# A change to a kernel

A Trainium2 kernel in raw Bass. Each change is traced through the code before it is run; then its result is given, and at the end why.

## The inputs

From the reference program:

~~~python
kernel_name = 'mk_gnn_preln_d2_gnn_r64_0bffca'
_drawn_inputs = setup_inputs
def setup_inputs(seed: int=0):
    np.random.seed(seed)
    _w = jnp.asarray
    def _rec_inputs():
        import jax
        import jax.numpy as jnp
        _gk = jax.random.key(seed)
        x = -0.0002117 + 1 * jax.random.normal(jax.random.fold_in(_gk, 1), (100000, 256), jnp.float32)
        src = jax.random.randint(jax.random.fold_in(_gk, 2), (25000,), 0, 100000, jnp.int32)
        dst = jax.random.randint(jax.random.fold_in(_gk, 3), (25000,), 0, 100000, jnp.int32)
        _o = jnp.argsort(dst, stable=True)
        src = src[_o]
        dst = dst[_o]
        edge_weight = jax.random.uniform(jax.random.fold_in(_gk, 14), (25000,), jnp.float32, 0.0, 1)
        return (x, src, dst, edge_weight)
    x, src, dst, edge_weight = _rec_inputs()
    def _L0_gnn_setup():
        import jax, jax.numpy as jnp
        import numpy as np
        N = 100000
        E = 50000
        D = 256
        key = jax.random.key(seed)
        ks = jax.random.split(key, 6)
        x = jax.random.normal(ks[0], (N, D), dtype=jnp.float32)
        row = jax.random.randint(ks[1], (E,), 0, N, dtype=jnp.int32)
        col = jax.random.randint(ks[2], (E,), 0, N, dtype=jnp.int32)
        values = jax.random.uniform(ks[3], (E,), dtype=jnp.float32)
        out_norm = jax.random.uniform(ks[4], (N, 1), dtype=jnp.float32)
        in_norm = jax.random.uniform(ks[5], (N, 1), dtype=jnp.float32)
        return {'x': x, 'row': row, 'col': col, 'values': values, 'out_norm': out_norm, 'in_norm': in_norm}
    _L0_gnn_all = _L0_gnn_setup()
    _L0_gnn_in = {k: v for k, v in _L0_gnn_all.items() if k in ()}
    del _L0_gnn_all
    def _L1_gnn_setup():
        import jax, jax.numpy as jnp
        import numpy as np
        N_NODES = 256
        D_FEAT = 256
        N_EDGES = 4096
        HIDDEN = 512
        D_OUT = 256
        key = jax.random.key(seed)
        ks = jax.random.split(key, 5)
        x = jax.random.normal(ks[0], (N_NODES, D_FEAT), dtype=jnp.float32)
        W1 = jax.random.normal(ks[1], (2 * D_FEAT, HIDDEN), dtype=jnp.float32) * (1.0 / np.sqrt(2 * D_FEAT))
        b1 = jnp.zeros((HIDDEN,), dtype=jnp.float32)
        W2 = jax.random.normal(ks[2], (HIDDEN, D_OUT), dtype=jnp.float32) * (1.0 / np.sqrt(HIDDEN))
        b2 = jnp.zeros((D_OUT,), dtype=jnp.float32)
        nn_index = jax.random.randint(ks[3], (2, N_EDGES), 0, N_NODES, dtype=jnp.int64)
        return {'x': x, 'W1': W1, 'b1': b1, 'W2': W2, 'b2': b2, 'nn_index': nn_index, 'k': 16}
    _L1_gnn_all = _L1_gnn_setup()
    _L1_gnn_in = {k: v for k, v in _L1_gnn_all.items() if k in ('W1', 'b1', 'W2', 'b2')}
    del _L1_gnn_all
    return {'x': x, 'src': src, 'dst': dst, 'edge_weight': edge_weight, 'L1_gnn_W1': _L1_gnn_in['W1'], 'L1_gnn_b1': _L1_gnn_in['b1'], 'L1_gnn_W2': _L1_gnn_in['W2'], 'L1_gnn_b2': _L1_gnn_in['b2']}
def setup_inputs(seed=0):
    import zlib
    import numpy as np
    out = dict(_drawn_inputs(seed))
    spreads = {'L1_gnn_b1': (0.0, 0.1), 'L1_gnn_b2': (0.0, 0.1)}
    factors = {}
    for name, (base, spread) in spreads.items():
        noise = np.random.default_rng([zlib.crc32(name.encode()), seed]).standard_normal(out[name].shape)
        drawn = base * np.exp(spread * noise) if base else spread * noise
        out[name] = jnp.asarray(drawn.astype(out[name].dtype))
    for name, factor in factors.items():
        out[name] = (out[name] * factor).astype(out[name].dtype)
    return out
~~~

## The kernel

This version passes the check below. Parts that the changes do not touch are left out, as marked.

~~~python
import concourse.bass as bass
from concourse import mybir
from contextlib import ExitStack
def gnn_preln_two_layers(nc, x, src, dst, edge_weight, w1, b1, w2, b2, out):
    fp32 = mybir.dt.float32
    fp32r = mybir.dt.float32r
    bf16 = mybir.dt.bfloat16
    fp16 = mybir.dt.float16
    i32 = mybir.dt.int32
    ALU = mybir.AluOpType
    ACT = mybir.ActivationFunctionType
    AX = mybir.AxisListType
    P = 128
    N, D = x.shape
# ... lines 15 to 17 left out
    T = E // EP
    assert EP * T == E
    W = 4
    NB = T // W
    HALF = NB // 2
    G = 2
    ROWS = out.shape[0]
    SPARE = N
    PADKEY = N + W * P
    LO = 128
    C = (PADKEY + P - 1) // LO // P + 1
    KF = 2 * D // P
    KD = D // P
    KH = HID // P
    CW = D + W
    EPS = 1e-5
    BULK = 400
    FLIGHT = 8
    x_flat = x.rearrange("n d -> (n d)").rearrange("(c a w) -> c a w", c=BULK, a=16)
    x1_d = nc.dram_tensor("x1", (ROWS, D), fp32).ap()
    x1_head = x1_d[0:N, :].rearrange("n d -> (n d)").rearrange("(c a w) -> c a w", c=BULK, a=16)
    x1_flat = x1_d.rearrange("n d -> (n d)").rearrange("(c a w) -> c a w", c=BULK, a=16)
    out_flat = out.rearrange("n d -> (n d)").rearrange("(c a w) -> c a w", c=BULK, a=16)
    ZR = ROWS - N
# ... lines 42 to 52 stand in the diff
    src_rows = src_rows_d.rearrange("(b j) p -> b (j p)", j=W)
    dst_rows = dst_rows_d.rearrange("(b j) p -> b (j p)", j=W)
    hi_rows = hi_rows_d.rearrange("k (b j) p -> b k (j p)", j=W)
    ctx = ExitStack()
    with ctx:
        def sb(name, shape, dt):
            return ctx.enter_context(nc.sbuf_tensor(name, shape, dt))
        def sem(name):
            return ctx.enter_context(nc.semaphore(name))
        keys = sb("keys", [P, 2, T], i32)
        row_idx = sb("row_idx", [P, T], i32)
        weight = sb("weight", [P, T], fp32)
        K_SRC, K_DST, K_SLO, K_DLO, K_VAL = range(5)
        per_edge = sb("per_edge", [P, NB, 5, W], fp32)
        degree = sb("degree", [P, NB, W], fp32)
        eps_col = sb("eps_col", [P, 1], fp32)
        ident = sb("ident", [P, P], fp32)
        hi_ident = sb("hi_ident", [P, C], fp32)
        lo_iota = sb("lo_iota", [P, LO], fp32)
        later = sb("later", [P, P], fp32)
        later_tile = sb("later_tile", [P, W, W], fp32)
        spare = sb("spare", [P, W], fp32)
        table = sb("table", [P, C, 2, LO], bf16)
        b1_col = sb("b1_col", [P, KH], fp32)
        b2_rows = sb("b2_rows", [P, 2, D], fp32)
        w1_hi = sb("w1_hi", [P, KF, HID], fp32r)
        w1_lo = sb("w1_lo", [P, KF, HID], fp32r)
        w2_hi = sb("w2_hi", [P, KH, D], fp32r)
        w2_lo = sb("w2_lo", [P, KH, D], fp32r)
        waited = sem("waited")
        bulk = [sem(f"bulk{k}") for k in range(FLIGHT)]
        bulk_out = [sem(f"bulk_out{k}") for k in range(FLIGHT)]
        with ExitStack() as stage:
            def sb(name, shape, dt):
                return stage.enter_context(nc.sbuf_tensor(name, shape, dt))
# ... lines 88 to 90 left out
            hi_i = sb("hi_i", [P, 2, T], i32)
            lo_i = sb("lo_i", [P, 2, T], i32)
# ... lines 93 to 96 left out
            w2_f = sb("w2_f", [P, KH, D], fp32)
            wd = sb("wd", [P, KD, HID], fp32)
            b1_f = sb("b1_f", [KH, P], fp32)
            zero_rows = sb("zero_rows", [100, ZR * D // 100], fp32)
            zero_bf = sb("zero_bf", [P, 512], bf16)
            CH = C * P // 2
            count_iota_i = sb("count_iota_i", [P, CH], i32)
            count_iota = sb("count_iota", [P, CH], fp16)
            lo_iota_i = sb("lo_iota_i", [P, LO], i32)
# ... lines 106 to 108 left out
            hi_ident_i = sb("hi_ident_i", [P, C], i32)
            part_i = sb("part_i", [P, W + 1], i32)
# ... lines 111 to 117 left out
            table_i = sb("table_i", [P, C, LO], i32)
            table_r = sb("table_r", [P, C, LO], i32)
# ... lines 120 to 146 left out
            def _(sp):
                sp.wait_ge(padded, 3)
                sp.dma_start(keys[0:EP, 0, :], src.rearrange("(p t) -> p t", t=T)).then_inc(edges_in, 16)
                sp.dma_start(keys[0:EP, 1, :], dst.rearrange("(p t) -> p t", t=T)).then_inc(edges_in, 16)
                sp.dma_start(weight[0:EP, :], edge_weight.rearrange("(p t) -> p t", t=T)).then_inc(edges_in, 16)
                sp.dma_start(w1_f[:], w1.rearrange("(k p) h -> p k h", p=P)).then_inc(weights_in, 16)
                sp.dma_start(w2_f[:], w2.rearrange("(k p) d -> p k d", p=P)).then_inc(weights_in, 16)
                sp.dma_start(b1_f[:], b1.rearrange("(k p) -> k p", p=P)).then_inc(weights_in, 16)
                for a in range(G):
                    sp.dma_start(b2_rows[:, a, :], b2.partition_broadcast(P)).then_inc(weights_in, 16)
                sp.wait_ge(zeroed, 1)
                sp.dma_start(spare_rows, zero_rows[:]).then_inc(rows_out, 16)
                for k in range(FLIGHT):
                    sp.dma_start(x1_head[k], x_flat[k]).then_inc(bulk[k], 16)
                with sp.Fori(1, PREP_ROUNDS) as r:
                    for k in range(FLIGHT):
                        sp.wait_ge(bulk[k], 16 * r)
                        sp.dma_start(x1_head[bass.ds(FLIGHT * r + k, 1)],
                                     x_flat[bass.ds(FLIGHT * r + k, 1)]).then_inc(bulk[k], 16)
            @block.scalar
            def _(act):
# ... lines 168 to 175 left out
                for half, (t0, n) in enumerate(((0, P), (P, T - P))):
                    act.dma_start(src_rows_d[t0:t0 + n, :], rows_f[0:n, 0, half, :]).then_inc(rows_out, 16)
                    act.dma_start(dst_rows_d[t0:t0 + n, :], rows_f[0:n, 1, half, :]).then_inc(rows_out, 16)
                    for key in range(2):
                        act.dma_start(hi_rows_d[key, t0:t0 + n, :],
                                     rows_h[0:n, key, half, :]).then_inc(rows_out, 16)
                act.wait_ge(rows_out, 16 * 9)
            @block.gpsimd
            def _(pool):
                for key in range(2):
                    nc.gpsimd.iota(keys[:, key, :], [[0, T]], base=PADKEY, channel_multiplier=1).then_inc(padded, 1)
# ... lines 187 to 205 left out
            def _(dve):
# ... lines 207 to 221 left out
                nc.vector.tensor_scalar(hi_i[:], keys[:], 7, None, ALU.logical_shift_right)
                nc.vector.tensor_scalar(lo_i[:], keys[:], LO - 1, None, ALU.bitwise_and)
                nc.vector.tensor_copy(keys_f[:], keys[:])
                nc.vector.tensor_scalar(row_idx[:], keys[:, 1, :], float(N - 1), None, ALU.min).then_inc(split_keys, 1)
# ... lines 226 to 234 left out
                nc.vector.scalar_tensor_tensor(hi_in_half[:], upper[:], float(-CH), hi_f[:, 1, :],
                                               ALU.mult, ALU.add).then_inc(split_keys, 1)
                nc.vector.scalar_tensor_tensor(lo_and_half[:].rearrange("p (b j) -> p b j", j=W),
                                               upper[:].rearrange("p (b j) -> p b j", j=W), float(LO),
                                               per_edge[:, :, K_DLO, :], ALU.mult, ALU.add).then_inc(split_keys, 1)
                dve.wait_ge(split_keys, 10)
                with dve.Fori(0, T // RUN) as r:
                    for j in range(RUN):
                        dve.wait_ge(hots_free, RUN * r + j + 1)
                        nc.vector.tensor_scalar(hot_lo[:, j % HOTS, :], count_iota[:, 0:2 * LO],
                                                lo_and_half[:, bass.ds(RUN * r + j, 1)], None, ALU.is_equal)
                        nc.vector.tensor_scalar(hot_hi[:, j % HOTS, :], count_iota[:], hi_in_half[:, bass.ds(RUN * r + j, 1)],
                                                None, ALU.is_equal).then_inc(hots_ready, 1)
                dve.wait_ge(rows_turned, 1)
                for h, n in enumerate((P, T - P)):
                    for key in range(2):
                        at = (2 * h + key) * P
                        nc.vector.tensor_copy(rows_f[0:n, key, h, :], ps_rows[0][0:n, at:at + P])
                        last = nc.vector.tensor_copy(rows_h[0:n, key, h, :], ps_rows[1][0:n, at:at + P])
# ... lines 254 to 271 left out
            def _(pe):
# ... lines 273 to 275 left out
                pe.sem_inc(hots_free, HOTS)
                with pe.Fori(0, T // RUN) as r:
# ... lines 278 to 280 left out
                            last = nc.tensor.matmul(ps_count[h][:, 0:CH], hot_lo[:, j % HOTS, h * LO:(h + 1) * LO],
                                                    hot_hi[:, j % HOTS, :], start=False, stop=False)
                        last.then_inc(hots_free, 1)
                for h in range(2):
                    last = nc.tensor.matmul(ps_count[h][:, 0:CH], zero_bf[:, 0:P], zero_bf[:, 0:CH],
                                            start=False, stop=True)
                last.then_inc(counted, 1)
                pe.wait_ge(idents_made, 1)
                for w, what in enumerate((keys_f, hi_f)):
                    for half, (t0, n) in enumerate(((0, P), (P, T - P))):
                        for key in range(2):
                            at = (2 * half + key) * P
                            last = nc.tensor.transpose(ps_rows[w][0:n, at:at + P], what[:, key, t0:t0 + n], ident[:])
                last.then_inc(rows_turned, 1)
                pe.wait_ge(weights_in, 80)
                nc.tensor.transpose(ps_b1[:, 0:KH], b1_f[:], ident[0:KH, 0:KH]).then_inc(b1_turned, 1)
                pe.wait_ge(copied, 2)
                for c in range(C):
                    last = nc.tensor.transpose(ps_tab[c // 4][:, (c % 4) * P:(c % 4 + 1) * P],
                                               node_count[:, c * P:(c + 1) * P], ident[:])
                last.then_inc(tabled, 1)
        with ExitStack() as stage:
            def sb(name, shape, dt):
# ... lines 304 to 310 stand in the diff
            cols = [sb(f"cols{q}", [P, 5, W], fp32) for q in range(2)]
            moments = sb("moments", [P, W, 6], fp32)
            mean_var = [sb(f"mean_var{q}", [P, W, 2], fp32) for q in range(2)]
            std = sb("std", [P, W], fp32)
            rstd = [sb(f"rstd{q}", [P, W], fp32) for q in range(2)]
            shift = [sb(f"shift{q}", [P, W], fp32) for q in range(2)]
            normed = [sb(f"normed{q}", [P, W, D], fp32) for q in range(2)]
            hot = sb("hot", [P, C, 2, W * P], bf16)
            picked = sb("picked", [P, 2, W, LO], bf16)
            deg = [sb(f"deg{q}", [P, 2, W], fp32) for q in range(2)]
            deg_max = sb("deg_max", [P, W], fp32)
            deg_prod = sb("deg_prod", [P, W], fp32)
            root = sb("root", [P, W], fp32)
            inv_root = sb("inv_root", [P, W], fp32)
            coef = [sb(f"coef{q}", [P, W], fp32) for q in range(2)]
            same = sb("same", [P, W, W * P], fp32r)
            same_later = sb("same_later", [P, W, P], bf16)
            dup_in = [sb(f"dup_in{q}", [P, W], fp32) for q in range(2)]
            msg = sb("msg", [P, W, D], fp32)
# ... lines 330 to 336 stand in the diff
            is_dup = sb("is_dup", [P, W], fp32)
            to_spare = sb("to_spare", [P, W], fp32)
# ... lines 339 to 353 stand in the diff
            rstd_done = sem("rstd_done")
            shift_done = sem("shift_done")
            normed_done = sem("normed_done")
            hot_ready = sem("hot_ready")
            deg_ready = sem("deg_ready")
            cols_ready = sem("cols_ready")
            same_ready = sem("same_ready")
            dup_in_done = sem("dup_in_done")
            deg_picked = sem("deg_picked")
            coef_steps = sem("coef_steps")
            root_done = sem("root_done")
            coef_ready = sem("coef_ready")
            msg_ready = sem("msg_ready")
            hi_ready = sem("hi_ready")
            lo_ready = sem("lo_ready")
# ... lines 369 to 378 stand in the diff
            @block.sync
            def _(sp):
                with sp.Fori(PREP_ROUNDS, ROUNDS) as r:
                    for k in range(FLIGHT):
# ... lines 383 to 456 stand in the diff
            @block.vector
            def _(dve):
                dve.sem_inc(src_row_free, 2)
                def moments_of(b, t, q):
                    dve.wait_ge(rows_in[q], 16 * W * (t + 1))
                    for j in range(W):
                        last = nc.vector.bn_stats(moments[:, j, :], rows[q][:, j, :])
                    last.then_inc(moments_done, 1)
                def mean_var_of(b, t, q):
                    dve.wait_ge(moments_done, b + 1)
                    dve.sem_inc(waited, 1)
                    for j in range(W):
                        last = nc.vector.bn_aggr(mean_var[q][:, j, :], moments[:, j, :])
                    last.then_inc(var_done, 1)
                def hots_of(b, t, q):
                    dve.wait_ge(hi_row_in[q], 16 * (t + 1))
                    dve.wait_ge(deg_ready, b + 1)
                    for c in range(C):
                        last = nc.vector.tensor_scalar(hot[:, c, :, :], hi_row[q][:], hi_ident[:, c:c + 1],
                                                       None, ALU.is_equal)
                    last.then_inc(hot_ready, 1)
                def scales_of(b, t, q):
                    dve.wait_ge(std_done, b + 1)
# ... lines 480 to 483 left out
                def degrees_of(b, t, q):
# ... lines 485 to 495 left out
                    nc.vector.tensor_copy(degree[:, bass.ds(b, 1), :], deg[q][:, 1, :])
# ... lines 497 to 519 left out
                def low_of(b, t, q):
                    dve.wait_ge(hi_ready, b + 1)
                    nc.vector.tensor_tensor(msg_lo[:], msg[:], msg_hi[:, :, 0:D].bitcast(fp32), ALU.subtract)\
                        .then_inc(lo_ready, 1)
                def dup_tiles_of(b, q):
                    dve.wait_ge(in_ring, b + 1)
                    nc.vector.tensor_tensor(dup_tile[:], sums_ring[:, bass.ds(b % RING0, 1), :, D:CW]
# ... lines 527 to 529 left out
                def dup_sum_of(b):
                    dve.wait_ge(idx_steps, 6 * b + 1)
                    nc.vector.tensor_reduce(dup[:], dup_tile[:], AX.X, ALU.add).then_inc(idx_steps, 1)
                def dup_all_of(b, q):
                    dve.wait_ge(idx_steps, 6 * b + 2)
                    nc.vector.tensor_tensor(dup_all[:], dup[:], dup_in[q][:], ALU.add).then_inc(idx_steps, 1)
# ... lines 536 to 541 left out
                def target_of(b, q):
                    dve.wait_ge(idx_steps, 6 * b + 5)
                    nc.vector.tensor_tensor(scatter_f[:], move[:], cols[q][:, K_SRC, :], ALU.add).then_inc(idx_steps, 1)
                def keep_target(b):
                    dve.wait_ge(idx_steps, 6 * b + 6)
                    dve.sem_inc(waited, 1)
                    nc.vector.tensor_copy(targets_all[:, bass.ds(b, 1), :], scatter_f[:]).then_inc(idx_ready, 1)
                def columns_of(b, t, q):
                    nc.vector.tensor_copy(cols[q][:], per_edge[:, bass.ds(b, 1), :, :]).then_inc(cols_ready, 1)
                def step(b, t, q, first=False, last=False):
# ... lines 552 to 582 left out
                    dve.sem_inc(src_row_free, 1)
# ... lines 584 to 592 left out
                with dve.Fori(0, HALF - 1) as i:
                    step(2 * i + 1, i, 1)
                    step(2 * i + 2, i + 1, 0)
                step(NB - 1, HALF - 1, 1, last=True)
                dup_tiles_of(NB - 1, 1)
                dup_sum_of(NB - 1)
                dup_all_of(NB - 1, 1)
                is_dup_of(NB - 1)
                move_of(NB - 1)
                target_of(NB - 1, 1)
                keep_target(NB - 1)
            @block.scalar
            def _(act):
                act.sem_inc(normed_done, 2)
                def load_hi(b, q):
                    if not (isinstance(b, int) and b < 2):
                        act.wait_ge(hot_ready, b - 1)
                    act.dma_start(hi_row[q][:], hi_rows[bass.ds(b, 1), :, :].partition_broadcast(P))\
                        .then_inc(hi_row_in[q], 16)
                def load_src(b, q):
                    act.wait_ge(src_row_free, b + 1)
                    act.dma_start(src_row[q][:], src_rows[bass.ds(b, 1), :].partition_broadcast(P))\
# ... lines 615 to 620 left out
                def norm(b, t, q):
                    act.wait_ge(shift_done, b + 1)
                    for j in range(W):
                        last = nc.scalar.activation(normed[q][:, j, :], rows[q][:, j, :], ACT.Relu,
# ... lines 625 to 629 left out
                def message(b, t, q):
# ... lines 631 to 638 left out
                    nc.scalar.activation(msg_hi[:, :, 0:D], msg[:], ACT.Copy).then_inc(hi_ready, 1)
                def to_ring(b, t, q):
                    act.wait_ge(summed, b + 2)
                    act.wait_ge(ring_free, b + 1)
                    act.sem_inc(waited, 1)
                    for j in range(W):
                        last = nc.scalar.activation(sums_ring[:, bass.ds(b % RING0, 1), j, :], ps_sum[j][:, 0:CW],
                                                    ACT.Copy)
                    last.then_inc(in_ring, 1)
# ... lines 648 to 666 left out
                with act.Fori(0, HALF - 2) as i:
                    step(2 * i + 1, i, 1)
                    step(2 * i + 2, i + 1, 0)
                step(NB - 3, HALF - 2, 1)
                step(NB - 2, HALF - 1, 0, load=False)
                step(NB - 1, HALF - 1, 1, last=True, load=False)
                to_ring(NB - 1, HALF - 1, 1)
            @block.tensor
            def _(pe):
                pe.sem_inc(deg_ready, 1)
                pe.sem_inc(summed, 1)
# ... lines 678 to 691 left out
                def sums(b):
                    pe.wait_ge(same_ready, b + 1)
                    pe.wait_ge(lo_ready, b + 1)
                    if not (isinstance(b, int) and b == 0):
                        pe.wait_ge(in_ring, b)
                    for a in range(W):
                        for j in range(W):
                            nc.tensor.matmul(ps_sum[a][:, 0:CW], same[:, j, a * P:(a + 1) * P], msg_hi[:, j, :],
                                             start=(j == 0), stop=False)
                        for j in range(W):
                            last = nc.tensor.matmul(ps_sum[a][:, 0:D], same[:, j, a * P:(a + 1) * P], msg_lo[:, j, :],
                                                    start=False, stop=(j == W - 1))
                    last.then_inc(summed, 1)
                degrees(0, 0)
                degrees(1, 1)
                sums(0)
                with pe.Fori(0, HALF - 1) as i:
                    degrees(2 * i + 2, 0)
                    sums(2 * i + 1)
                    degrees(2 * i + 3, 1)
                    sums(2 * i + 2)
                sums(NB - 1)
        with ExitStack() as stage:
            def sb(name, shape, dt):
# ... lines 716 to 722 stand in the diff
            e_mean_var = [sb(f"e_mean_var{q}", [P, 2 * W, 2], fp32) for q in range(2)]
            e_std = sb("e_std", [P, 2 * W], fp32)
            e_rstd = [sb(f"e_rstd{q}", [P, 2 * W], fp32) for q in range(2)]
            e_shift = [sb(f"e_shift{q}", [P, 2 * W], fp32) for q in range(2)]
            e_normed = sb("e_normed", [P, 2 * W, D], fp32)
            feat_hi = sb("feat_hi", [P, KF, W * P], fp32r)
            feat_lo = sb("feat_lo", [P, KF, W * P], fp32r)
            hid = [sb(f"hid{h}", [P, W * P], fp32) for h in range(2)]
            hid_hi = sb("hid_hi", [P, KH, W * P], fp32r)
            hid_lo = sb("hid_lo", [P, KH, W * P], fp32r)
            out_hi = sb("out_hi", [P, W, D], fp32r)
            out_lo = sb("out_lo", [P, W, D], fp32r)
            dst_col = [sb(f"dst_col{q}", [P, W], fp32) for q in range(2)]
            deg_col = [sb(f"deg_col{q}", [P, W], fp32) for q in range(2)]
            deg_eps = sb("deg_eps", [P, W], fp32)
            inv_deg = [sb(f"inv_deg{q}", [P, W], fp32) for q in range(2)]
            peers = [sb(f"peers{q}", [P, W, G * P], fp32r) for q in range(2)]
            after = sb("after", [P, G, G * P], bf16)
            peers_after = sb("peers_after", [P, W, G * P], bf16)
            n_after = sb("n_after", [P, W], fp32)
            e_is_dup = sb("e_is_dup", [P, W], fp32)
            e_to_spare = sb("e_to_spare", [P, W], fp32)
# ... lines 745 to 753 stand in the diff
            ps_m = [pb(f"ps_m{h}", [P, G * D], fp32) for h in range(2)]
            ps_s = [pb(f"ps_s{h}", [P, G * D], fp32) for h in range(2)]
# ... lines 756 to 762 stand in the diff
            e_rstd_done = sem("e_rstd_done")
            e_shift_done = sem("e_shift_done")
            e_normed_done = sem("e_normed_done")
            turned = sem("turned")
            feat_hi_done = sem("feat_hi_done")
            feat_lo_done = sem("feat_lo_done")
            mm1_done = sem("mm1_done")
            relu_done = sem("relu_done")
            hid_hi_done = sem("hid_hi_done")
            hid_lo_done = sem("hid_lo_done")
            mm2_done = sem("mm2_done")
            b2_added = sem("b2_added")
            out_hi_done = sem("out_hi_done")
            out_lo_done = sem("out_lo_done")
            e_cols_done = sem("e_cols_done")
            e_deg_done = sem("e_deg_done")
            inv_deg_done = sem("inv_deg_done")
            after_made = sem("after_made")
# ... lines 781 to 793 stand in the diff
            def following(b, t, q):
                return b + 1, t + q, 1 - q
            def first(b):
                return isinstance(b, int) and b == 0
            @block.sync
            def _(sp):
                for k in range(FLIGHT):
                    sp.dma_start(out_flat[k], x1_flat[k]).then_inc(bulk_out[k], 16)
                with sp.Fori(1, ROUNDS) as r:
                    for k in range(FLIGHT):
# ... lines 804 to 885 stand in the diff
                nc.vector.memset(after[:], 0.0).then_inc(after_made, 1)
                dve.wait_ge(after_made, 1)
                nc.vector.memset(after[:, 0, P:G * P], 1.0)
                nc.vector.tensor_copy(after[:, 0, 0:P], later[:])
                nc.vector.tensor_copy(after[:, 1, P:G * P], later[:]).then_inc(after_made, 1)
                dve.wait_ge(after_made, 2)
                def moments_of(b, t, q, part):
                    if part == 0:
                        dve.wait_ge(ends_in[q], 16 * 2 * W * (t + 1))
                    for r in range(part * W, (part + 1) * W):
                        last = nc.vector.bn_stats(e_moments[:, r, :], ends[q][:, r, :])
                    if part == 1:
                        last.then_inc(e_moments_done, 1)
                def mean_var_of(b, t, q):
                    dve.wait_ge(e_moments_done, b + 1)
                    dve.sem_inc(waited, 1)
                    for r in range(2 * W):
                        last = nc.vector.bn_aggr(e_mean_var[q][:, r, :], e_moments[:, r, :])
                    last.then_inc(e_var_done, 1)
                def scales_of(b, t, q):
                    dve.wait_ge(e_std_done, b + 1)
                    nc.vector.reciprocal(e_rstd[q][:], e_std[:]).then_inc(e_rstd_done, 1)
                    dve.wait_ge(e_rstd_done, b + 1)
                    nc.vector.scalar_tensor_tensor(e_shift[q][:], e_mean_var[q][:, :, 0], -1.0, e_rstd[q][:],
                                                   ALU.mult, ALU.mult).then_inc(e_shift_done, 1)
                def peers_of(b, t, q):
                    nc.vector.tensor_copy(dst_col[q][:], per_edge[:, bass.ds(b, 1), K_DST, :])
                    nc.vector.tensor_copy(deg_col[q][:], degree[:, bass.ds(b, 1), :]).then_inc(e_cols_done, 1)
                    dve.wait_ge(e_cols_done, b + 1)
                    nc.vector.tensor_scalar(deg_eps[:], deg_col[q][:], 1e-8, None, ALU.add).then_inc(e_deg_done, 1)
                    dve.wait_ge(dst_row_in[q], 16 * (t + 1))
                    dve.wait_ge(e_summed, GROUPS * b)
# ... lines 918 to 922 left out
                def after_of(b, t, q):
# ... lines 924 to 930 left out
                    dve.wait_ge(e_in_ring, GROUPS * b)
                    nc.vector.reciprocal(inv_deg[q][:], deg_eps[:]).then_inc(inv_deg_done, 1)
                    nc.vector.tensor_tensor(e_to_spare[:], spare[:], dst_col[q][:], ALU.subtract)
                def targets_of(b, t, q):
                    dve.wait_ge(n_after_done, b + 1)
                    dve.sem_inc(dst_row_free, 1)
# ... lines 937 to 940 left out
                    nc.vector.tensor_tensor(e_target[:], e_move[:], dst_col[q][:], ALU.add).then_inc(e_idx_steps, 1)
                    dve.wait_ge(e_idx_steps, 3 * b + 3)
                    dve.sem_inc(waited, 1)
                    nc.vector.tensor_copy(e_targets_all[:, bass.ds(b, 1), :], e_target[:]).then_inc(e_target_ready, 1)
# ... lines 945 to 952 left out
                def add_b2(b, g):
                    dve.wait_ge(mm2_done, GROUPS * b + g + 1)
                    nc.vector.tensor_tensor(out_sum[g][:], ps_m[g][:], b2_rows[:].rearrange("p a d -> p (a d)"),
                                            ALU.add).then_inc(b2_added, 1)
                def out_low(b, g):
                    dve.wait_ge(out_hi_done, GROUPS * b + g + 1)
# ... lines 959 to 996 left out
                with dve.Fori(0, HALF - 2) as i:
                    step(2 * i + 1, i, 1)
                    step(2 * i + 2, i + 1, 0)
                step(NB - 3, HALF - 2, 1)
                step(NB - 2, HALF - 1, 0, second=False)
                step(NB - 1, HALF - 1, 1, last=True, second=False)
            @block.scalar
            def _(act):
                act.sem_inc(e_normed_done, 2)
                act.sem_inc(e_in_ring, GROUPS)
                def load_keys(b, q):
                    act.wait_ge(dst_row_free, b + 1)
                    act.dma_start(dst_row[q][:], dst_rows[bass.ds(b, 1), :].partition_broadcast(P))\
# ... lines 1010 to 1016 left out
                def norm(b, t, q, r0, r1):
# ... lines 1018 to 1021 left out
                    for r in range(r0, r1):
                        last = nc.scalar.activation(e_normed[:, r, :], ends[q][:, r, :], ACT.Relu,
# ... lines 1024 to 1037 left out
                def out_high(b, g):
                    act.wait_ge(b2_added, GROUPS * b + g + 1)
                    nc.scalar.activation(out_hi[:, G * g:G * g + G, :].rearrange("p a d -> p (a d)"), out_sum[g][:],
                                         ACT.Copy).then_inc(out_hi_done, 1)
                def scale(b, q, g):
                    act.wait_ge(e_summed, GROUPS * (b + 1) + g + 1)
                    act.wait_ge(e_ring_free, b + 1)
                    act.wait_ge(inv_deg_done, b + 1)
                    act.sem_inc(waited, 1)
                    for a in range(G):
                        j = G * g + a
                        last = nc.scalar.activation(e_ring[:, bass.ds(b % RING1, 1), j, :], ps_s[g][:, a * D:(a + 1) * D],
                                                    ACT.Copy, scale=inv_deg[q][:, j:j + 1])
                    last.then_inc(e_in_ring, 1)
                def step(b, t, q, last=False, load=True):
# ... lines 1053 to 1065 left out
                    for g in range(GROUPS):
# ... lines 1067 to 1081 left out
                with act.Fori(0, HALF - 2) as i:
                    step(2 * i + 1, i, 1)
                    step(2 * i + 2, i + 1, 0)
                step(NB - 3, HALF - 2, 1)
                step(NB - 2, HALF - 1, 0, load=False)
                step(NB - 1, HALF - 1, 1, last=True, load=False)
                for g in range(GROUPS):
                    scale(NB - 1, 1, g)
            @block.tensor
            def _(pe):
                pe.sem_inc(e_summed, GROUPS)
                def turn(b, k):
# ... lines 1094 to 1097 left out
                    end, c = k // KD, k % KD
                    for j in range(W):
                        last = nc.tensor.transpose(ps_t[k % 2][:, j * P:(j + 1) * P],
                                                   e_normed[:, end * W + j, c * P:(c + 1) * P], ident[:])
# ... lines 1102 to 1113 left out
                def mlp_out(b, g):
                    if g == 0:
                        pe.wait_ge(hid_lo_done, KH * (b + 1))
                    if not first(b):
                        pe.wait_ge(b2_added, GROUPS * (b - 1) + g + 1)
                    for a in range(G):
                        at = (G * g + a) * P
                        for m in range(KH):
                            for n, (h, w) in enumerate(((hid_hi, w2_hi), (hid_hi, w2_lo), (hid_lo, w2_hi))):
                                last = nc.tensor.matmul(ps_m[g][:, a * D:(a + 1) * D], h[:, m, at:at + P], w[:, m, :],
                                                        start=(m == 0 and n == 0), stop=(m == KH - 1 and n == 2))
                    last.then_inc(mm2_done, 1)
                def sums(b, q):
                    pe.wait_ge(peers_ready, b + 1)
                    for g in range(GROUPS):
                        pe.wait_ge(out_lo_done, GROUPS * b + g + 1)
                        pe.wait_ge(e_in_ring, GROUPS * b + g + 1)
                        for a in range(G):
                            for n, part in enumerate((out_hi, out_lo)):
                                for j in range(G * g, G * g + G):
                                    last = nc.tensor.matmul(ps_s[g][:, a * D:(a + 1) * D],
# ... lines 1135 to 1138 left out
                def step(b, t, q, last=False):
# ... lines 1140 to 1142 left out
                    for g in range(GROUPS):
# ... lines 1144 to 1150 left out
                with pe.Fori(0, HALF - 1) as i:
                    step(2 * i + 1, i, 1)
                    step(2 * i + 2, i + 1, 0)
                step(NB - 1, HALF - 1, 1, last=True)
                sums(NB - 1, 1)
# ... lines 1156 to 1172 left out
~~~

## The check

Each version is built for the chip and then run in the instruction-level simulator with its race detector on. The run must end, and the outputs must be finite and agree with the reference within bounds. A version can fail by a data race, a semaphore race, a deadlock, NaN or inf, wrong values, a read of memory that it has not written, or a refusal by the build. The simulator fills memory that was never written with NaN and refuses most reads of bytes that still belong to an earlier tile.

## Change 1, to the kernel above

~~~diff
--- before.py
+++ after.py
@@ -42,11 +42,10 @@
     spare_rows = x1_d[N:ROWS, :].rearrange("(p a) d -> p (a d)", p=100)
     ROUNDS = BULK // FLIGHT
     PREP_ROUNDS = 16
-    RING0 = 24
-    RING1 = 18
-    LEAD1 = RING1 + 2
-    LAG = 4
-    LAG1 = 6
+    RING0 = 26
+    RING1 = 20
+    LEAD0 = 24
+    LEAD1 = 20
     src_rows_d = nc.dram_tensor("src_rows", (T, P), fp32).ap()
     dst_rows_d = nc.dram_tensor("dst_rows", (T, P), fp32).ap()
     hi_rows_d = nc.dram_tensor("hi_rows", (2, T, P), fp16).ap()
@@ -304,7 +303,6 @@
                 return stage.enter_context(nc.sbuf_tensor(name, shape, dt))
             def pb(name, shape, dt):
                 return stage.enter_context(nc.psum_tensor(name, shape, dt))
-            gather_idx = [sb(f"gather_idx{q}", [P, W], i32) for q in range(2)]
             rows = [sb(f"rows{q}", [P, W, D], fp32) for q in range(2)]
             src_row = [sb(f"src_row{q}", [P, W * P], fp32) for q in range(2)]
             hi_row = [sb(f"hi_row{q}", [P, 2, W * P], fp16) for q in range(2)]
@@ -330,7 +328,6 @@
             msg_hi = sb("msg_hi", [P, W, CW], fp32r)
             msg_lo = sb("msg_lo", [P, W, D], fp32r)
             sums_ring = sb("sums_ring", [P, RING0, W, CW], fp32)
-            add_rows = [sb(f"add_rows{q}", [P, W, D], fp32) for q in range(2)]
             dup_tile = sb("dup_tile", [P, W, W], fp32)
             dup = sb("dup", [P, W], fp32)
             dup_all = sb("dup_all", [P, W], fp32)
@@ -339,15 +336,12 @@
             move = sb("move", [P, W], fp32)
             scatter_f = sb("scatter_f", [P, W], fp32)
             targets_all = sb("targets_all", [P, NB, W], i32)
-            scatter_idx = [sb(f"scatter_idx{q}", [P, W], i32) for q in range(2)]
             ps_deg = [[pb(f"ps_deg{q}{k}", [P, W * P], fp32) for k in range(2)] for q in range(2)]
             ps_sum = [pb(f"ps_sum{a}", [P, 512], fp32) for a in range(W)]
             rows_in = [sem(f"rows_in{q}") for q in range(2)]
             src_row_in = [sem(f"src_row_in{q}") for q in range(2)]
             hi_row_in = [sem(f"hi_row_in{q}") for q in range(2)]
-            add_rows_in = [sem(f"add_rows_in{q}") for q in range(2)]
             src_row_free = sem("src_row_free")
-            idx_staged = sem("idx_staged")
             moments_done = sem("moments_done")
             var_done = sem("var_done")
             std_done = sem("std_done")
@@ -369,10 +363,8 @@
             summed = sem("summed")
             in_ring = sem("in_ring")
             ring_free = sem("ring_free")
-            add_rows_free = sem("add_rows_free")
             idx_steps = sem("idx_steps")
             idx_ready = sem("idx_ready")
-            target_staged = sem("target_staged")
             scattered = sem("scattered")
             cnt_cols = sem("cnt_cols")
             block = stage.enter_context(nc.Block())
@@ -383,74 +375,41 @@
                         sp.wait_ge(bulk[k], 16 * r)
                         sp.dma_start(x1_head[bass.ds(FLIGHT * r + k, 1)],
                                      x_flat[bass.ds(FLIGHT * r + k, 1)]).then_inc(bulk[k], 16)
-                with sp.Fori(0, HALF) as t:
-                    for q in range(2):
-                        b = 2 * t + q
-                        sp.wait_ge(in_ring, b + 1)
-                        sp.wait_ge(add_rows_free, b + 1)
-                        sp.sem_inc(waited, 1)
-                        sp.dma_start(add_rows[q][:], sums_ring[:, bass.ds(b % RING0, 1), :, 0:D])\
-                            .then_inc(add_rows_in[q], 16)
             @block.gpsimd
             def _(pool):
                 nc.gpsimd.memset(msg_hi[:, :, D:CW].bitcast(fp32), 0.0).then_inc(cnt_cols, 1)
                 pool.wait_ge(cnt_cols, 1)
                 for j in range(W):
                     nc.gpsimd.memset(msg_hi[:, j, D + j:D + j + 1].bitcast(fp32), 1.0).then_inc(cnt_cols, 1)
-                pool.sem_inc(add_rows_free, 2)
                 pool.sem_inc(ring_free, RING0)
-                def gather(b, q, half):
-                    if half == 0:
+                def gather(b, j):
+                    if j == 0 and b >= 2:
                         pool.wait_ge(normed_done, b + 1)
-                        pool.sem_inc(waited, 1)
-                        nc.gpsimd.tensor_copy(gather_idx[q][:], row_idx[:, bass.ds(W * b, W)]).then_inc(idx_staged, 1)
-                        pool.wait_ge(idx_staged, b + 1)
-                        pool.sem_inc(waited, 1)
-                    for j in range(half * W // 2, (half + 1) * W // 2):
-                        pool.indirect_dma_start(
-                            out=rows[q][:, j, :], out_offset=None, in_=x,
-                            in_offset=bass.IndirectOffsetOnAxis(ap=gather_idx[q][:, j:j + 1], axis=0))\
-                            .then_inc(rows_in[q], 16)
-                def scatter(b, t, q):
+                    pool.indirect_dma_start(
+                        out=rows[b % 2][:, j, :], out_offset=None, in_=x,
+                        in_offset=bass.IndirectOffsetOnAxis(ap=row_idx[:, W * b + j:W * b + j + 1], axis=0))\
+                        .then_inc(rows_in[b % 2], 16)
+                def scatter(b):
+                    pool.wait_ge(in_ring, b + 1)
                     pool.wait_ge(idx_ready, b + 1)
-                    pool.sem_inc(waited, 1)
-                    nc.gpsimd.tensor_copy(scatter_idx[q][:], targets_all[:, bass.ds(b, 1), :]).then_inc(target_staged, 1)
-                    pool.wait_ge(target_staged, b + 1)
-                    pool.wait_ge(add_rows_in[q], 16 * (t + 1))
-                    pool.sem_inc(waited, 1)
                     for j in range(W):
                         pool.indirect_dma_start(
-                            out=x1_d, out_offset=bass.IndirectOffsetOnAxis(ap=scatter_idx[q][:, j:j + 1], axis=0),
-                            in_=add_rows[q][:, j, :], in_offset=None, compute_op=ALU.add)\
+                            out=x1_d, out_offset=bass.IndirectOffsetOnAxis(ap=targets_all[:, b, j:j + 1], axis=0),
+                            in_=sums_ring[:, b % RING0, j, 0:D], in_offset=None, compute_op=ALU.add)\
                             .then_inc(scattered, 16)
                 def scatter_end(b):
                     pool.wait_ge(scattered, 16 * W * (b + 1))
-                    pool.sem_inc(add_rows_free, 1)
                     pool.sem_inc(ring_free, 1)
-                for b in range(2):
-                    gather(b, b, 0)
-                    gather(b, b, 1)
-                with pool.Fori(1, RING0 // 2) as t:
-                    for q in range(2):
-                        gather(2 * t + q, q, 0)
-                        gather(2 * t + q, q, 1)
+                for b in range(LEAD0):
+                    for j in range(W):
+                        gather(b, j)
                 for k in range(FLIGHT):
                     pool.wait_ge(bulk[k], 16 * ROUNDS)
-                FAST0 = (RING0 + 2 - LAG - 2) // 2
-                with pool.Fori(0, FAST0) as n:
-                    for u in range(4):
-                        scatter(4 * n + u, 2 * n + u // 2, u % 2)
-                        gather(2 * n + RING0 + u // 2, u // 2, u % 2)
-                        scatter_end(4 * n + u)
-                EVEN0 = NB - RING0 - 2 * FAST0
-                with pool.Fori(0, EVEN0 // 2) as n:
-                    for q in range(2):
-                        scatter(2 * n + 4 * FAST0 + q, n + 2 * FAST0, q)
-                        gather(2 * n + RING0 + 2 * FAST0 + q, q, 0)
-                        gather(2 * n + RING0 + 2 * FAST0 + q, q, 1)
-                        scatter_end(2 * n + 4 * FAST0 + q)
-                for b in range(4 * FAST0 + EVEN0, NB):
-                    scatter(b, b // 2, b % 2)
+                left = W * (NB - LEAD0)
+                for b in range(NB):
+                    scatter(b)
+                    for n in range(left * b // NB, left * (b + 1) // NB):
+                        gather(LEAD0 + n // W, n % W)
                     scatter_end(b)
             def following(b, t, q):
                 return b + 1, t + q, 1 - q
@@ -716,7 +675,6 @@
                 return stage.enter_context(nc.sbuf_tensor(name, shape, dt))
             def pb(name, shape, dt):
                 return stage.enter_context(nc.psum_tensor(name, shape, dt))
-            ends_idx = [sb(f"ends_idx{q}", [P, 2, W], i32) for q in range(2)]
             ends = [sb(f"ends{q}", [P, 2 * W, D], fp32) for q in range(2)]
             dst_row = [sb(f"dst_row{q}", [P, W * P], fp32) for q in range(2)]
             e_moments = sb("e_moments", [P, 2 * W, 6], fp32)
@@ -745,9 +703,7 @@
             e_move = sb("e_move", [P, W], fp32)
             e_target = sb("e_target", [P, W], fp32)
             e_targets_all = sb("e_targets_all", [P, NB, W], i32)
-            target_idx = [sb(f"target_idx{q}", [P, W], i32) for q in range(2)]
             e_ring = sb("e_ring", [P, RING1, W, D], fp32)
-            e_add_rows = [sb(f"e_add_rows{q}", [P, W, D], fp32) for q in range(2)]
             ps_t = [pb(f"ps_t{h}", [P, W * P], fp32) for h in range(2)]
             ps_h = [pb(f"ps_h{h}", [P, W * P], fp32) for h in range(2)]
             out_sum = [sb(f"out_sum{h}", [P, G * D], fp32) for h in range(2)]
@@ -756,7 +712,6 @@
             ends_in = [sem(f"ends_in{q}") for q in range(2)]
             dst_row_in = [sem(f"dst_row_in{q}") for q in range(2)]
             dst_row_free = sem("dst_row_free")
-            ends_staged = sem("ends_staged")
             e_moments_done = sem("e_moments_done")
             e_var_done = sem("e_var_done")
             e_std_done = sem("e_std_done")
@@ -781,13 +736,10 @@
             peers_ready = sem("peers_ready")
             n_after_done = sem("n_after_done")
             e_idx_steps = sem("e_idx_steps")
-            e_target_staged = sem("e_target_staged")
             e_target_ready = sem("e_target_ready")
             e_summed = sem("e_summed")
             e_in_ring = sem("e_in_ring")
             e_ring_free = sem("e_ring_free")
-            e_add_in = [sem(f"e_add_in{q}") for q in range(2)]
-            e_add_free = sem("e_add_free")
             e_scattered = sem("e_scattered")
             GROUPS = W // G
             block = stage.enter_context(nc.Block())
@@ -804,82 +756,42 @@
                         sp.wait_ge(bulk_out[k], 16 * r)
                         sp.dma_start(out_flat[bass.ds(FLIGHT * r + k, 1)],
                                      x1_flat[bass.ds(FLIGHT * r + k, 1)]).then_inc(bulk_out[k], 16)
-                with sp.Fori(0, HALF) as t:
-                    for q in range(2):
-                        b = 2 * t + q
-                        sp.wait_ge(e_in_ring, GROUPS * (b + 2))
-                        sp.sem_inc(waited, 1)
-                        sp.wait_ge(e_add_free, b + 1)
-                        sp.sem_inc(waited, 1)
-                        sp.dma_start(e_add_rows[q][:], e_ring[:, bass.ds(b % RING1, 1), :, :])\
-                            .then_inc(e_add_in[q], 16)
             @block.gpsimd
             def _(pool):
-                pool.sem_inc(e_add_free, 2)
                 pool.sem_inc(e_ring_free, RING1)
-                def gather(b, q, end):
-                    if end == 0:
+                def gather(b, n):
+                    end, j = n // W, n % W
+                    if n == 0 and b >= 2:
                         pool.wait_ge(e_normed_done, b + 1)
-                        pool.sem_inc(waited, 1)
-                        nc.gpsimd.tensor_copy(ends_idx[q][:], keys[:, :, bass.ds(W * b, W)]).then_inc(ends_staged, 1)
-                        pool.wait_ge(ends_staged, b + 1)
-                        pool.sem_inc(waited, 1)
-                    for j in range(W):
-                        pool.indirect_dma_start(
-                            out=ends[q][:, end * W + j, :], out_offset=None, in_=x1_d,
-                            in_offset=bass.IndirectOffsetOnAxis(ap=ends_idx[q][:, 1 - end, j:j + 1], axis=0))\
-                            .then_inc(ends_in[q], 16)
-                def scatter(b, t, q, g):
+                    at = W * b + j
+                    pool.indirect_dma_start(
+                        out=ends[b % 2][:, n, :], out_offset=None, in_=x1_d,
+                        in_offset=bass.IndirectOffsetOnAxis(ap=keys[:, 1 - end, at:at + 1], axis=0))\
+                        .then_inc(ends_in[b % 2], 16)
+                def scatter(b, g):
+                    pool.wait_ge(e_in_ring, GROUPS * (b + 1) + g + 1)
                     if g == 0:
                         pool.wait_ge(e_target_ready, b + 1)
-                        pool.sem_inc(waited, 1)
-                        nc.gpsimd.tensor_copy(target_idx[q][:], e_targets_all[:, bass.ds(b, 1), :])\
-                            .then_inc(e_target_staged, 1)
-                        pool.wait_ge(e_target_staged, b + 1)
-                        pool.wait_ge(e_add_in[q], 16 * (t + 1))
-                        pool.sem_inc(waited, 1)
                     for j in range(G * g, G * g + G):
                         pool.indirect_dma_start(
-                            out=out, out_offset=bass.IndirectOffsetOnAxis(ap=target_idx[q][:, j:j + 1], axis=0),
-                            in_=e_add_rows[q][:, j, :], in_offset=None, compute_op=ALU.add)\
+                            out=out, out_offset=bass.IndirectOffsetOnAxis(ap=e_targets_all[:, b, j:j + 1], axis=0),
+                            in_=e_ring[:, b % RING1, j, :], in_offset=None, compute_op=ALU.add)\
                             .then_inc(e_scattered, 16)
                 def scatter_end(b, g):
                     pool.wait_ge(e_scattered, 16 * G * (GROUPS * b + g + 1))
-                    pool.sem_inc(waited, 1)
                     if g == GROUPS - 1:
-                        pool.sem_inc(e_add_free, 1)
                         pool.sem_inc(e_ring_free, 1)
-                for b in range(2):
-                    gather(b, b, 0)
-                    gather(b, b, 1)
-                with pool.Fori(1, LEAD1 // 2) as t:
-                    for q in range(2):
-                        gather(2 * t + q, q, 0)
-                        gather(2 * t + q, q, 1)
+                for b in range(LEAD1):
+                    for n in range(2 * W):
+                        gather(b, n)
                 for k in range(FLIGHT):
                     pool.wait_ge(bulk_out[k], 16 * ROUNDS)
-                FAST1 = min((LEAD1 - LAG1) // 2, (NB - LEAD1) // 4)
-                with pool.Fori(0, FAST1) as n:
-                    for u in range(6):
-                        for g in range(GROUPS):
-                            scatter(6 * n + u, 3 * n + u // 2, u % 2, g)
-                            slot = GROUPS * u + g
-                            if slot % 3 != 2:
-                                half = slot // 3 * 2 + slot % 3
-                                gather(4 * n + LEAD1 + half // 2, half // 2 % 2, half % 2)
-                            scatter_end(6 * n + u, g)
-                EVEN1 = NB - LEAD1 - 4 * FAST1
-                if EVEN1:
-                    with pool.Fori(0, EVEN1 // 2) as n:
-                        for q in range(2):
-                            for g in range(GROUPS):
-                                scatter(2 * n + 6 * FAST1 + q, n + 3 * FAST1, q, g)
-                                gather(2 * n + LEAD1 + 4 * FAST1 + q, q, g)
-                                scatter_end(2 * n + 6 * FAST1 + q, g)
-                for b in range(6 * FAST1 + EVEN1, NB):
-                    for g in range(GROUPS):
-                        scatter(b, b // 2, b % 2, g)
-                        scatter_end(b, g)
+                left = 2 * W * (NB - LEAD1)
+                for c in range(GROUPS * NB):
+                    scatter(c // GROUPS, c % GROUPS)
+                    for n in range(left * c // (GROUPS * NB), left * (c + 1) // (GROUPS * NB)):
+                        gather(LEAD1 + n // (2 * W), n % (2 * W))
+                    scatter_end(c // GROUPS, c % GROUPS)
             @block.vector
             def _(dve):
                 dve.sem_inc(dst_row_free, 2)
~~~

### Trace

1. The diff, hunk by hunk.
 - Constants: RING0 24 to 26, RING1 18 to 20, LEAD0=24 and LEAD1=20; LAG and LAG1 go.
 - Layer 0 buffers: `gather_idx`, `add_rows` and `scatter_idx` go; `sums_ring` grows by two slots.
 - Layer 0 semaphores: `add_rows_in`, `idx_staged`, `add_rows_free` and `target_staged` go.
 - Layer 0 sync: the copy from `sums_ring` to `add_rows` goes.
 - Layer 0 pool: `gather` and `scatter` take Python ints. Offsets come straight from `row_idx` and `targets_all`, and data from `sums_ring`. One unrolled loop spreads `left` gathers over NB scatters.
 - Layer 1: the same with `ends_idx`, `target_idx`, `e_add_rows`, `ends_staged`, `e_target_staged`, `e_add_in` and `e_add_free`; gathers are spread over `GROUPS * NB` scatter calls.

2. Sizes. E=25000 and `assert EP * T == E`. `keys[0:EP, ...]` has 128 partitions, so EP is at most 128. The halves `(0, P), (P, T - P)` need T between 129 and 256. The divisors leave T=200 (EP=125) or T=250 (EP=100). `src_rows_d.rearrange("(b j) p -> ...", j=W)` needs T to be a multiple of 4, so T=200, NB=50, HALF=25.

3. Space. One `sums_ring` slot is W*CW*4 = 4*260*4 = 4160 bytes per partition, so two add 8320. Removed are `add_rows` 2*4096=8192, `gather_idx` 32 and `scatter_idx` 32, together 8256. The net is +64 bytes. Layer 1 adds 2*4096=8192 and removes 8192+64+32, a net of -96. Growth is tiny.

4. Are the new offset operands written before they are read? `row_idx` is written in the first stage by `tensor_scalar(row_idx[:], ...)`, and `keys` by the iotas and the loads there, before the layer blocks. `targets_all[:, b, :]` is written by `keep_target`, which raises `idx_ready`, and `scatter` waits `idx_ready >= b + 1`. `e_targets_all` has `e_target_ready` likewise. Each offset is an i32 `[P, 1]` slice, the form the staged copies had.

5. Is the ring read safely? `to_ring(b)` raises `in_ring` on its last activation. The Trainium skill's PSUM page says that ScalarE's queue is strict FIFO and that an increment on an engine instruction fires on completion. `scatter(b)` waits `in_ring >= b + 1`. Reuse: `to_ring(26)` waits `ring_free >= 27`, and the initial 26 plus one from `scatter_end(0)` gives 27, after `scattered >= 64`. That closes the reuse of slot 0.

6. Is `rows[q]` overwritten early? `gather(2, 0)` waits `normed_done >= 3`; the scalar block starts it at 2, so one norm must have finished, that of batch 0. Dropping the wait for b below 2 loses nothing, since 2 was there from `act.sem_inc(normed_done, 2)`. Within a batch only j=0 waits, and j=1..3 follow on the same queue, so they are issued after that wait. `rows_in[q]` of batch b+2 cannot start before batch b is normalised, so its counts do not mix with an earlier wait.

7. First trips of layer 0. Gathers 0 to 23 are issued before any scatter. Gather 23 needs `normed_done >= 24`, that is, norm of batch 21. The vector and scalar engines can go that far: `to_ring(21)` needs only `ring_free >= 22`, and 26 are free at the start. Then `pool.wait_ge(bulk[k], 16 * ROUNDS)` rests on the sync loops, which remain and no longer wait on Pool at all. No cycle here.

8. The spread. left = 4*(50-24) = 104. Before `scatter(b)` Pool has issued 24 full batches plus 104*b//50 single gathers.
 - b=0: none; scatter 0 needs batch 0. After it n=0 and 1 are issued.
 - b=25: 104*25//50 = 52, so 13 more batches, 0 to 36 are out. Scatter 25 has plenty.
 - b=40: 4160//50 = 83, so batches 24 to 43 and three of batch 44. The margin has shrunk to about four batches.
 The gathers advance by 0.52 batch per scatter, so the scatters catch up. Does the last gather still come before the scatter that depends on it?

9. The end.
 - b=47: 4888//50 = 97, n=0..96 issued. n=96 is batch 24+24=48, j=0. Batches up to 47 are complete.
 - b=48: 4992//50 = 99, n=0..98 issued. n=98 is batch 48, j=2. The gather n=99, batch 48 j=3, is issued only after `scatter(48)`, in `range(99, 101)`.
 - b=49: 5096//50 = 101. n=101, 102 and 103, batch 49 j=1..3, come after `scatter(49)`.
 So `scatter(48)` stands in Pool's stream in front of one of batch 48's own gathers.

10. Can `scatter(48)` proceed without that gather? It begins with `pool.wait_ge(in_ring, b + 1)`, so 49. `in_ring` is raised once per `to_ring`, so 49 needs `to_ring(48)`. That waits `summed >= 50`, where `pe.sem_inc(summed, 1)` gives one, so `sums(48)` must have ended. `sums(48)` waits `lo_ready >= 49`, raised by `low_of(48)` after `hi_ready >= 49`, which is the message of batch 48. Batch 48's norm waits `shift_done >= 49`, a chain that starts at `moments_of`, whose `dve.wait_ge(rows_in[q], 16 * W * (t + 1))` with t=24, q=0 asks for 1600.

11. Count for `rows_in[0]`. Batches 0, 2, ..., 48 are 25 batches; 25*4*16 = 1600 needs every one of their gathers. With batch 48 j=3 missing the total is 1584. Vector stays at that wait, and nothing else increments `rows_in[0]`. The omitted lines of `message` and of the step order do not matter to this count: `moments_of(48)` cannot finish, nor can `norm(48)`, which the message scales. Pool, Vector, Scalar and TensorE then wait on each other for ever.

12. Could it stop even sooner? If a step of the vector or scalar engine takes the next batch's moments before finishing the earlier one, `scatter(47)` may already stop, because only j=0 of batch 48 is out. The step bodies are left out; 48 is the latest point. The old schedule had all gathers out by its 46th scatter (FAST0=10 covers 40 scatters, EVEN0=6 the next six), so it kept a gap of four that this spread lacks.

13. Layer 1, briefly. left = 8*30 = 240 over 100 calls. At c=96 (b=48, g=0), 240*96//100 = 230, so n=0..229 are out, and n=229 is batch 48, position 5. Positions 6 and 7 come later, while `scatter(48, 0)` waits `e_in_ring >= 2*49+1 = 99`. The scalar block starts it at 2, so 99 means 97 scales, the first of batch 48, which needs `ends_in[0]` at 16*8*25=3200. It has the same defect, though layer 0 stops first.

14. Other faults? The removed waits on `add_rows_in` and `add_rows_free` guarded buffers that no longer exist. Scatters to `x1_d` stay serial through `scatter_end`. No race or illegal operand shows in the changed lines.

15. Weighing. The cycle in step 11 depends only on static counts, so it holds on every schedule, and it is met before layer 1 begins. The forecast is a deadlock in layer 0, at scatter 48 at the latest.

Verdict before the run: it deadlocks (chance of passing: 3 in 100).

### Result

The version deadlocked.

~~~text
DeadlockException: Deadlock detected!
simulate(): machine quiescent with 9 timeline(s) still parked — deadlock:
  Core 0: PL waits for DVE, DVE waits for PL.
  The program has branches, so an instruction said to be still to come may never run.
  Core 0: PL is stuck at I-1875 (RegisterMove, just before kernel.py:396): idx_ready (Sem165) is 44 and must be >= 45. DVE I-2213 (TensorCopy, kernel.py:507) adds 1 on each pass of its loop, and DVE is stuck in that loop at I-2205; 3 more instructions would add to it.
  Core 0: DVE is stuck at I-2205 (BNStats, kernel.py:422): rows_in0 (Sem136) is 1520 and must be >= 1536. PL I-1888 (DMACopy, kernel.py:388) would add 16, but comes 9 instructions after I-1875, where PL is stuck; 4 more instructions would add to it.
  Core 0: PE is stuck at I-3093 (EventSemaphore, just before kernel.py:658): lo_ready (Sem160) is 45 and must be >= 46. DVE I-2236 (TensorTensor, kernel.py:481) adds 1 on each pass of its loop, and DVE is stuck in that loop at I-2205; 2 more instructions would add to it.
  Core 0: SP is stuck at I-3326 (EventSemaphore, just before kernel.py:753): barrier_Pool_Activation_PE_DVE_SP_release (Sem97) is 0 and must be >= 1. PL I-3329 (EventSemaphore) would add 4, but comes 88 instructions after I-1875, where PL is stuck; 1 mo
~~~

## Trying a fix

Step 12 names this fault. Pool at scatter(44) has issued 104*44//50 = 91 gathers, ending at batch 46, j=2; `idx_ready` is 44, not 45. Vector's `rows_in0` is 1520, not 1536: j=3 is missing. Step 13's spread needs the same cure: old gaps, `LAG = 4`, `LAG1 = 6`.

~~~diff
--- before.py
+++ after.py
@@ -47,4 +47,6 @@
     LEAD0 = 24
     LEAD1 = 20
+    LAG = 4
+    LAG1 = 6
     src_rows_d = nc.dram_tensor("src_rows", (T, P), fp32).ap()
     dst_rows_d = nc.dram_tensor("dst_rows", (T, P), fp32).ap()
@@ -409,5 +411,5 @@
                 for b in range(NB):
                     scatter(b)
-                    for n in range(left * b // NB, left * (b + 1) // NB):
+                    for n in range(min(left, left * b // (NB - LAG)), min(left, left * (b + 1) // (NB - LAG))):
                         gather(LEAD0 + n // W, n % W)
                     scatter_end(b)
@@ -788,7 +790,8 @@
                     pool.wait_ge(bulk_out[k], 16 * ROUNDS)
                 left = 2 * W * (NB - LEAD1)
+                spread = GROUPS * (NB - LAG1)
                 for c in range(GROUPS * NB):
                     scatter(c // GROUPS, c % GROUPS)
-                    for n in range(left * c // (GROUPS * NB), left * (c + 1) // (GROUPS * NB)):
+                    for n in range(min(left, left * c // spread), min(left, left * (c + 1) // spread)):
                         gather(LEAD1 + n // (2 * W), n % (2 * W))
                     scatter_end(c // GROUPS, c % GROUPS)
~~~

Before scatter(44) 99 gathers are out and before scatter(46) all 104, so batch b+3 is always complete. Layer 1 has batch b+5 complete, as the old schedule had. Neither lead exceeds its start of 24 or 20 batches by a whole batch. Space is unchanged. The risk is a fault in layer 1 that the first stop hid; its step bodies are left out. A pass is likely. Chance of passing: 87 in 100.

The patched version passed the check.

The run confirms that the deadlock is gone in layer 0 and that layer 1's new spread passes; the patched version was not run on a chip. The counts 91, 99 and 104 above leave out the 96 gathers of the first 24 batches. The patch cures the fault: the missing gathers now come ahead of the scatters that need them. It gives up the spread over the last trips, since `scatter(46)` to `scatter(49)` and layer 1's last 12 calls have no gathers between them. Layer 1's hunk was not tested alone.

## Why change 1 failed

In one in-order stream, whatever of that stream's own work a wait depends on must be issued in front of it, the batches that the consumer loads ahead included. The rule comes from the code's static counts. Before the change, the loops kept this: layer 0's gathers were all out before `scatter` of batch 46, and layer 1's before that of batch 44. The Trainium skill's page on hangs names unsatisfiable semaphore waits as a cause, so a chip would hang too (not run).

The trace in hindsight. The forecast before the run was right. Steps 9 to 11 decided it: `scatter(48)` stands ahead of gather n=99, and 1584 never reaches 1600. That cycle is sound, but the run stops earlier, at `scatter(44)`.

Step 12 is false in "`scatter(47)` may already stop": with one batch of lookahead the first stop is scatter 46, since 104*46//50 = 95 leaves out n=95, batch 47 j=3. The run shows two batches, hence 44. That step put the lookahead as a condition, since the step bodies are left out, but miscounted its first stop; its "48 is the latest point" holds.

Step 13's layer 1 counts recount correctly, but no run reached them; the patched version replaces that spread. The patched version keeps the lines of steps 4, 5 and 14, on offsets and ring reuse, and passed.

To carry over. When gathers and scatters share one in-order queue and their interleaving is respread, count at the last trips the gathers issued before each scatter, against the batch the consumer must have loaded, lookahead included, before it can release that scatter.
